# A change to a kernel

A Trainium2 kernel in raw Bass. Each change is traced through the code before it is run; then its result is given, and at the end why.

## The inputs

From the reference program:

~~~python
kernel_name = 'mk_vit_tower_postln_d1_tok_img1024_r4_bcb6dd'
~~~

The reference program's inputs, by name, type and shape:

~~~text
x: float32 [16, 3, 96, 96]
L0_tok_W: float32 [256, 768]
L0_tok_b: float32 [256]
L0_tok_cls_token: float32 [1, 1, 256]
L0_tok_pos_embedding: float32 [1, 37, 256]
L0_attn_ln1_g: float32 [256]
L0_attn_ln1_b: float32 [256]
L0_attn_ln2_g: float32 [256]
L0_attn_ln2_b: float32 [256]
L0_attn_q_U: float32 [256, 16, 48]
L0_attn_q_V: float32 [16, 48, 16]
L0_attn_q_b: float32 [16, 16]
L0_attn_k_U: float32 [256, 16, 48]
L0_attn_k_V: float32 [16, 48, 16]
L0_attn_k_b: float32 [16, 16]
L0_attn_v_U: float32 [256, 16, 48]
L0_attn_v_V: float32 [16, 48, 16]
L0_attn_v_b: float32 [16, 16]
L0_attn_out_U: float32 [256, 192]
L0_attn_out_V: float32 [192, 256]
L0_attn_out_b: float32 [256]
L0_attn_fc1_U: float32 [256, 128]
L0_attn_fc1_V: float32 [128, 1024]
L0_attn_fc1_b: float32 [1024]
L0_attn_fc2_U: float32 [1024, 128]
L0_attn_fc2_V: float32 [128, 256]
L0_attn_fc2_b: float32 [256]
L0_ffn_gate_w: float32 [15, 256]
L0_ffn_fc1_w: float32 [15, 512, 256]
L0_ffn_fc1_b: float32 [15, 512]
L0_ffn_geglu_mult: float32 [15, 256]
L0_ffn_fc2_w: float32 [15, 256, 256]
L0_ffn_fc2_b: float32 [15, 256]
L0_ffn_s_fc1_w: float32 [1024, 256]
L0_ffn_s_fc1_b: float32 [1024]
L0_ffn_s_geglu_mult: float32 [512]
L0_ffn_s_fc2_w: float32 [256, 512]
L0_ffn_s_fc2_b: float32 [256]
~~~

## The kernel

This version passes the check below. Parts that the changes do not touch are left out, as marked.

~~~python
from contextlib import ExitStack
import numpy as np
import concourse.bass as bass
from concourse import mybir
F32 = mybir.dt.float32
BF16 = mybir.dt.bfloat16
I32 = mybir.dt.int32
U32 = mybir.dt.uint32
ACT = mybir.ActivationFunctionType
ALU = mybir.AluOpType
AX = mybir.AxisListType
P = 128
B, CH, IMG, PATCH = 16, 3, 96, 16
NPATCH = (IMG // PATCH) ** 2
S = NPATCH + 1
T = B * S
# ... lines 17 to 20 left out
D = 256
DC = D // P
KP = CH * PATCH * PATCH // P
EC = 256 + B * NPATCH
# ... lines 25 to 34 left out
E, TOPK, F, FS = 15, 3, 256, 512
NS = FS // F
NE = NS + E
FC = F // P
W1C, W2C = DC * 2 * F, FC * D
WC = W1C + W2C
# ... lines 41 to 48 left out
TT = 5
# ... lines 50 to 57 left out
SUM_BANK = (6, 7, 5, 4, 3)
WARMS = 9
# ... lines 60 to 69 stand in the diff
NSUM = (T + SUMS - 1) // SUMS
SUM_LAST = T - (NSUM - 1) * SUMS
YC = PC * (TT - 1)
# ... lines 73 to 81 stand in the diff
ROWS_AHEAD = 4
LESS_TO = (3, 6, 9, E)
# ... lines 84 to 86 left out
def _col(n):
    global _v
    _v += n
    return _v - n
C_TOKB, C_POS, C_CLS = _col(DC), _col(DC * S), _col(DC)
C_LN1G, C_LN1B, C_LN2G, C_LN2B = _col(DC), _col(DC), _col(DC), _col(DC)
C_QB, C_KB, C_VB = _col(DC), _col(DC), _col(DC)
C_FC1B, C_RES = _col(FIC), _col(2 * DC)
NVEC = _v
_v = 0
# ... lines 97 to 103 stand in the diff
C_TILE_TM = _col(NT)
C_COL = _col(TOPK * TT)
NRTE = _v
def vit_tower_kernel(nc, embed, vecs, csts, vrows, ut, out_u, out_v, fc1_u, fc1_v, fc2_u, fc2_v,
                     gate, shared, experts, mults, bias1, rtes, b2, out, comb_dram, x_dram, y_dram):
    ctx = ExitStack()
    with ctx:
        def sb(name, shape, dt=F32):
            return ctx.enter_context(nc.sbuf_tensor(name, shape, dt))
        def sem(name):
            return ctx.enter_context(nc.semaphore(name))
# ... lines 115 to 117 left out
        pt_mem, tw_mem = emb_mem[:, 0:KP * B * NPATCH], emb_mem[:, KP * B * NPATCH:KP * EC]
# ... lines 119 to 137 left out
        wres = sb("wres", [P, E * WC])
# ... lines 139 to 153 left out
        fac_mem = sb("fac_mem", [P, ROWS_AHEAD * 2 * F])
# ... lines 155 to 200 left out
        mult = sb("mult", [P, E * FC])
        rte = sb("rte", [P, NRTE])
        tri_bf = sb("tri_bf", [P, P], BF16)
        ones_bf = sb("ones_bf", [P, P], BF16)
# ... lines 205 to 212 stand in the diff
        picked = sb("picked", [P, 2, TOPK * TT])
        pick_i = sb("pick_i", [P, TOPK * TT], I32)
        within_i = sb("within_i", [P, TOPK * TT], I32)
        low_bits = sb("low_bits", [P, TOPK * TT], I32)
        tm_t = sb("tm_t", [P, TOPK * TT])
# ... lines 218 to 225 stand in the diff
        stats = sb("stats", [P, TT, 6])
        moments = sb("moments", [P, TT, 2])
        dev = sb("dev", [P, 3, TT])
        hm = pt_mem[:, 0:FIC * HT].rearrange("p (f t) -> p f t", f=FIC)
# ... lines 230 to 235 left out
        hot_tile = hot_mem[:, TOPK * TT * 4 * NT:TOPK * TT * 5 * NT].rearrange("p (q i) -> p q i", q=TOPK * TT)
        mix_at = NXG * D + WC
        mix_end = mix_at + PC * (TT - 1) * SUMS
        mix = emb_mem[0:KS, mix_at:mix_end].rearrange("p (j t s) -> p j t s", j=PC, t=TT - 1)
# ... lines 240 to 246 stand in the diff
        xT = cT_mem[:, 0:2 * D].rearrange("p (a c s) -> p a c s", a=2, c=DC)
        aT = cT_mem[:, 2 * D:4 * D].rearrange("p (a f s) -> p a f s", a=2, f=FC)
        gel_r = h1_mem[:, 0:2 * F].rearrange("p (a f) -> p a f", a=2)
        a_r = fac_mem[:, 0:NAR * F].rearrange("p (a f) -> p a f", a=NAR)
        rows_st = ln_mem[:, 0:TT * D].rearrange("p (t d) -> p t d", t=TT)
        ys = ln_mem[:, TT * D:(TT + NYS) * D].rearrange("p (i d) -> p i d", i=NYS)
        f2u_mem = f2u[:, :, :].rearrange("p f r -> p (f r)")
        h3_mem = h3[:, :, :].rearrange("p c t -> p (c t)")
# ... lines 255 to 271 stand in the diff
        ld_mlp = sem("ld_mlp")
        ld_sh = [sem(f"ld_sh{e}") for e in range(NS)]
        ld_w = [sem(f"ld_w{j}") for j in range(EARLY // 2)]
# ... lines 275 to 281 stand in the diff
        emb_mm, emb_done = sem("emb_mm"), sem("emb_done")
# ... lines 283 to 299 left out
        xr_mm, xr_out = sem("xr_mm"), sem("xr_out")
# ... lines 301 to 307 stand in the diff
        fin_mm, fin_st, fin, fin_sd, fin_rs, fin_out = (
# ... lines 309 to 347 left out
        def less_first(pool, e):
# ... lines 349 to 351 left out
            for c in range(DC):
                nc.gpsimd.tensor_tensor(w1(e, c), w1(e, c), row, ALU.subtract).then_inc(less_done, 1)
        def all_scaled(eng):
            eng.wait_ge(scaled, FC * (NS + MULT_POOL))
            eng.wait_ge(scaled_a, FC * (E - MULT_POOL))
        def rows_written(eng):
            for j in range(NYS):
                eng.wait_ge(st_y[j], 16 * ((NT - 1 - j) // NYS + 1))
            eng.wait_ge(y2_mm, NT)
# ... lines 361 to 371 left out
        def _(sp):
            sp.dma_start(tw_sb[:, 0], embed[:, 0, 0:D]).then_inc(ld_emb[0], 16)
            sp.dma_start(pt_sb[:, 0], embed[:, 0, D:EC]).then_inc(ld_pt, 16)
            for k in range(1, KP):
                sp.dma_start(emb[:, k], embed[:, k]).then_inc(ld_emb[k], 16)
            sp.dma_start(vec[:, :], vecs).then_inc(ld_vec, 16)
            sp.dma_start(cst[:, :], csts).then_inc(ld_cst, 16)
            sp.dma_start(fac_mem[:, 0:3 * DC * RB * DH], vrows).then_inc(ld_vr, 16)
# ... lines 380 to 406 left out
            sp.dma_start(rte[:, :], rtes).then_inc(ld_rte, 16)
# ... lines 408 to 428 left out
            sp.dma_start(x_dram[(TT - 1) * P:T, :], rows_st[0:LAST, TT - 1]).then_inc(st_x, 16)
            sp.wait_ge(init_done, 7)
# ... lines 431 to 437 left out
            for q in range(4):
                rows = comb_dram.rearrange("e (t q c) -> e t q c", q=4, c=32)[:, :, q, :]
# ... lines 440 to 452 stand in the diff
                read_rows(nc.sync, t)
# ... lines 454 to 462 left out
        def _(pool):
# ... lines 464 to 495 left out
            def turn(p, par, ahead):
# ... lines 497 to 514 left out
            def sums(n):
                pool.wait_ge(op_done, DC * (n + 1))
                pool.tensor_tensor(half(hs, n), xc[:, n], half(h1, n), ALU.add).then_inc(sum_done, 1)
# ... lines 518 to 528 left out
            pool.tensor_copy(tri_bf[:, :], rte[:, C_TRI:C_TRI + P]).then_inc(tri_done, 1)
# ... lines 530 to 569 left out
        def _(act):
# ... lines 571 to 641 left out
            def turn(p, par, ahead):
# ... lines 643 to 697 left out
            def unit(k, u, e, n):
# ... lines 699 to 702 left out
                nc.scalar.activation(gel[:, j], ps[:, 4 + 2 * j, 0:HT], ACT.Gelu,
                                     bias=stage[:, e, WC + j:WC + j + 1]).then_inc(gel_done, 1)
# ... lines 705 to 713 left out
            def tile_in(i):
                act.wait_ge(xt_mm, i + 1)
                if i >= 2:
                    act.wait_ge(f1_mm, i - 1)
                nc.scalar.activation(xT[:, i % 2].rearrange("p c s -> p (c s)"),
                                     ps[:, 6 + i % 2, 0:D], ACT.Copy).then_inc(xt_done, 1)
            def gate(i):
                act.wait_ge(f1_mm, i + 1)
                if i >= 2:
                    act.wait_ge(a_done, i - 1)
                nc.scalar.activation(gel_r[:, i % 2], ps[:, 4 + i % 2, F:2 * F], ACT.Gelu).then_inc(ge_done, 1)
            def tile_out(i):
                act.wait_ge(y2_mm, i + 1)
# ... lines 727 to 732 left out
            for j in range(0, NT, 2):
# ... lines 734 to 737 left out
                for i in range(j + 2, min(j + 4, NT)):
                    if j:
# ... lines 740 to 746 stand in the diff
                t = TILES_OUT[i]
# ... lines 748 to 762 left out
        def _(dve):
            nc.vector.memset(fill[:, :], 0.0).then_inc(init_done, 1)
            nc.vector.memset(eps_t[:, :], EPS).then_inc(init_done, 1)
# ... lines 766 to 770 left out
            def centre_chunk(k):
                dve.wait_ge(ld_emb[k], 16)
                nc.vector.tensor_reduce(tw_sum[:, k:k + 1], tw_sb[:, k], AX.X, ALU.add).then_inc(tw_cen, 1)
                dve.wait_ge(tw_cen, 2 * k + 1)
                nc.vector.scalar_tensor_tensor(tw_sb[:, k], tw_sum[:, k:k + 1].to_broadcast([P, D]), -1.0 / D,
                                               tw_sb[:, k], ALU.mult, ALU.add).then_inc(tw_cen, 1)
            centre_chunk(0)
            nc.vector.memset(comb[:, :, :], 1.0).then_inc(init_done, 1)
            nc.vector.memset(lg[:, :, :], -BIG).then_inc(init_done, 1)
# ... lines 780 to 787 stand in the diff
                dve.wait_ge(ld_vec, 16)
                pos = vec[:, C_POS:C_POS + DC * S].rearrange("p (c s) -> p c s", c=DC)
                nc.vector.tensor_tensor(place_b[:, :, 1:S], pos[:, :, 1:S],
                                        vec[:, C_TOKB:C_TOKB + DC].unsqueeze(2).to_broadcast([P, DC, NPATCH]),
                                        ALU.add).then_inc(place_done, 1)
                nc.vector.tensor_tensor(place_b[:, :, 0], pos[:, :, 0], vec[:, C_CLS:C_CLS + DC],
                                        ALU.add).then_inc(place_done, 1)
                nc.vector.tensor_copy(place_b[:, :, S:S + 2], vec[:, C_RES:C_RES + 2 * DC].rearrange("p (c v) -> p c v", c=DC)) \
                    .then_inc(place_done, 1)
            def centre_biases():
                dve.wait_ge(mean_mm, 1)
                nc.vector.tensor_tensor(place_b[:, :, :], place_b[:, :, :],
                                        ps[:, 6, 0:S + 2].unsqueeze(1).to_broadcast([P, DC, S + 2]),
                                        ALU.subtract).then_inc(place_done, 1)
# ... lines 802 to 805 left out
            for at in (0, QB):
                nc.vector.tensor_copy(ident_bf[at:at + QB, :], cst[at:at + QB, C_ID + at:C_ID + at + S]).then_inc(init_done, 1)
            nc.vector.tensor_copy(caus_bf[:, :].rearrange("p (h s) -> p h s", h=HC),
                                  cst[:, C_CAUS:C_CAUS + S].unsqueeze(1).to_broadcast([P, HC, S])).then_inc(init_done, 1)
            for u in range(2):
                nc.vector.tensor_copy(v3[:, u, :, DH], cst[0:G3 * S, C_HEAD:C_HEAD + H]).then_inc(init_done, 1)
            centre_biases()
            dve.wait_ge(place_done, 4)
            for n in range(NH):
                nc.vector.tensor_copy(xc[:, n].rearrange("p c (b s) -> p c b s", b=HB)[:, :, :, 0],
                                      place_b[:, :, 0:1].to_broadcast([P, DC, HB])).then_inc(emb_done, 1)
            for n in range(NH):
                for c in range(DC):
                    dve.wait_ge(emb_mm, 2 * n + c + 1)
                    nc.vector.tensor_tensor(
# ... lines 821 to 823 left out
                        ALU.add).then_inc(emb_done, 1)
            def centre_weights():
                dve.wait_ge(ld_out, 32)
                nc.vector.tensor_reduce(w_sum[0:RO, 0:2], ov_sb[:, :, :], AX.X, ALU.add).then_inc(w_cen, 1)
                dve.wait_ge(ld_mlp, 96)
                nc.vector.tensor_reduce(w_sum[:, 2:3], f2v[:, :], AX.X, ALU.add).then_inc(w_cen, 1)
                dve.wait_ge(w_cen, 1)
                nc.vector.scalar_tensor_tensor(
                    ov_sb[:, :, :], w_sum[0:RO, 0:2].unsqueeze(2).to_broadcast([RO, 2, D]), -1.0 / D, ov_sb[:, :, :],
                    ALU.mult, ALU.add).then_inc(w_cen, 1)
                dve.wait_ge(w_cen, 2)
                nc.vector.scalar_tensor_tensor(
                    f2v[:, :], w_sum[:, 2:3].to_broadcast([P, D]), -1.0 / D, f2v[:, :],
                    ALU.mult, ALU.add).then_inc(w_cen, 1)
# ... lines 838 to 881 left out
            def keys_out(n):
                for c in range(DC):
                    g = 6 * n + 2 + c
                    dve.wait_ge(pr_mm, g + 1)
                    nc.vector.tensor_scalar(kT[:, c, n * HT:(n + 1) * HT], ps[:, PROJ_BANK[g], 0:HT],
                                            vec[:, C_KB + c:C_KB + c + 1], None, ALU.add).then_inc(k_done, 1)
            def by_head(par):
                return ps[0:QROWS, 2 * par:2 * par + 2, 0:HC * S].rearrange("p c (h s) -> p c h s", h=HC)
            def maxima(p, par):
                dve.wait_ge(s_mm, p + 1)
                nc.vector.tensor_reduce(mx[0:QROWS, par].rearrange("p (c h) -> p c h", c=DC), by_head(par),
                                        AX.X, ALU.max).then_inc(s_max, 1)
            def centred(p, par):
# ... lines 895 to 897 left out
                nc.vector.tensor_tensor(
                    dsc[0:QROWS, par].rearrange("p (c h) s -> p c h s", c=DC), by_head(par),
                    mx[0:QROWS, par].rearrange("p (c h) -> p c h", c=DC).unsqueeze(3)
                    .to_broadcast([QROWS, DC, HC, S]), ALU.subtract).then_inc(s_cen, 1)
# ... lines 902 to 916 left out
            def attention_out(n, chunks=(0, 1)):
                for c in chunks:
                    dve.wait_ge(op_mm, 2 * n + c + 1)
                    nc.vector.scalar_tensor_tensor(
                        h1[:, c, n * HT:(n + 1) * HT], ps[:, OP_BANK[n] + c, 0:HT],
                        res_b[:, c, 0:1],
                        xc[:, n, c], ALU.add, ALU.add).then_inc(op_done, 1)
            def context(p):
# ... lines 925 to 930 left out
                nc.vector.tensor_tensor(
                    cx[0:QROWS], sums[:, :, 0:DH],
                    rsm[0:QROWS, par].unsqueeze(2).to_broadcast([QROWS, H, DH]), ALU.mult).then_inc(cx_done, 1)
            def turn(p, par, ahead):
# ... lines 935 to 949 left out
            def mlp_out(n):
                for c in range(DC):
                    dve.wait_ge(mo_mm, 2 * n + c + 1)
                    nc.vector.scalar_tensor_tensor(
                        hs[:, c, n * HT:(n + 1) * HT], ps[:, MO_BANK + c, 0:HT], res_b[:, c, 1:2],
                        hs[:, c, n * HT:(n + 1) * HT], ALU.add, ALU.add).then_inc(mo_done, 1)
            def z1_out(n):
                dve.wait_ge(z1_mm, n + 1)
                nc.vector.tensor_scalar(z1[:, n], ps[:, n, 0:HT], z_b[:, 0:1], None, ALU.add).then_inc(z1_done, 1)
# ... lines 959 to 983 left out
            flat = mask[:, 0:TT].rearrange("p t e -> p (t e)")
            def select():
# ... lines 986 to 991 left out
                nc.vector.memset(top[:, :, TOPK:8], BIG).then_inc(top_done, 1)
# ... lines 993 to 997 left out
                nc.vector.scalar_tensor_tensor(
                    mask[:, 0:TT], rep[:, :, 0:E], -BIG / 2,
                    rte[:, C_VALID:C_VALID + TT * E].rearrange("p (t e) -> p t e", t=TT),
                    ALU.is_lt, ALU.mult).then_inc(mask_done, 1)
            def order():
# ... lines 1003 to 1008 stand in the diff
            def softmax_end():
                dve.wait_ge(gt_exp, 1)
                link(nc.vector.tensor_reduce(g1[:, :], lg[:, :, 0:E], AX.X, ALU.add))
# ... lines 1012 to 1018 left out
            def weigh():
# ... lines 1020 to 1026 left out
                nc.vector.tensor_tensor(comb[:, :, NS:NE], rep[:, :, 0:E],
                                        g1[:, :].unsqueeze(2).to_broadcast([P, TT, E]), ALU.mult).then_inc(comb_done, 1)
# ... lines 1029 to 1031 left out
            def choose_weights():
                pick_of(1, comb[:, :, NS:NE])
                dve.wait_ge(rt, RT_END + TOPK)
                reduce_pick(1, pick_done)
            def pick_of(v, of):
                for q in range(TOPK):
                    nc.vector.scalar_tensor_tensor(
                        pick[:, v, q].rearrange("p (t e) -> p t e", t=TT),
                        rank[:, :].rearrange("p (t e) -> p t e", t=TT), q + 1.0, of,
                        ALU.is_equal, ALU.mult).then_inc(rt, 1)
            def reduce_pick(v, done):
# ... lines 1043 to 1106 stand in the diff
                    nc.vector.tensor_tensor(hot_val[:, :, v], hot_tile[:, :, :],
                                            rte[:, of:of + nq].unsqueeze(2).to_broadcast([P, nq, NT]),
                                            ALU.mult).then_inc(rt, 1)
            def places_hot(k):
                nc.vector.tensor_tensor(hot[:, k * TT:(k + 1) * TT],
                                        place[:, 1, k * TT:(k + 1) * TT].unsqueeze(2).to_broadcast([P, TT, P]),
# ... lines 1113 to 1127 stand in the diff
                nc.vector.tensor_copy(tab[:, :, :].rearrange("p v i -> p (v i)"), tabs[:, NT:4 * NT]).then_inc(tab_out, 1)
                dve.wait_ge(tab_out, 1)
                nc.vector.tensor_tensor(gather_i[:, :], tabs[:, 0:NT], tab[:, 0], ALU.add).then_inc(idx_done, 1)
                nc.vector.scalar_tensor_tensor(tab[:, 1], tabs[:, 0:NT], float(YC), tab[:, 1],
                                               ALU.mult, ALU.add).then_inc(tab_out, 1)
                dve.wait_ge(tab_out, 2)
                nc.vector.tensor_tensor(tab[:, 1], tab[:, 1], tab[:, 2], ALU.add).then_inc(tab_out, 1)
# ... lines 1135 to 1137 left out
            def routing(k):
# ... lines 1139 to 1146 left out
                if k == 4:
                    for q in range(TOPK):
                        places_hot(q)
                if k == 5:
                    tables()
# ... lines 1152 to 1157 stand in the diff
                dve.wait_ge(gel_done, k + 1)
                if n == 1 and u < 3:
                    dve.wait_ge(y_mm, u + 1)
                nc.vector.scalar_tensor_tensor(
                    a_sh[:, u] if u < 3 else a_late[:, n * HT:(n + 1) * HT], ps[:, 5 + 2 * j, 0:HT], stage[:, e, WC + FC + j:WC + FC + j + 1], gel[:, j],
                    ALU.add, ALU.mult).then_inc(t1_done, 1)
                routing(k)
            shared_units(unit)
            def add_input(n):
                for c in range(DC):
                    dve.wait_ge(y_mm, 3 * (n + 1))
                    nc.vector.tensor_tensor(hs[:, c, n * HT:(n + 1) * HT], ps[:, 2 * n + c, 0:HT],
                                            h3[:, c, n * HT:(n + 1) * HT], ALU.add).then_inc(y_done, 1)
            add_input(0)
            add_input(1)
            def gated(i):
# ... lines 1174 to 1176 left out
                if i >= NAR:
                    dve.wait_ge(at_mm, i - NAR + 1)
                nc.vector.tensor_tensor(a_r[:, i % NAR], ps[:, 4 + i % 2, 0:F], gel_r[:, i % 2],
                                        ALU.mult).then_inc(a_done, 1)
            def gated_in(i):
                dve.wait_ge(at_mm, i + 1)
                if i >= 2:
                    dve.wait_ge(y2_mm, i - 1)
                nc.vector.tensor_copy(aT[:, i % 2].rearrange("p f s -> p (f s)"),
                                      ps[:, 2 + i % 2, 0:F]).then_inc(at_done, 1)
# ... lines 1187 to 1193 left out
            def mixing_last(j):
                rows = slice(SUMS * j, SUMS * (j + 1))
                nc.vector.tensor_tensor(
                    mix_last[:, j],
# ... lines 1198 to 1208 stand in the diff
                if j == 2:
# ... lines 1210 to 1212 left out
                if 4 <= j < 4 + 2 * PC:
                    for k in range(TOPK):
                        mixing((j - 4) // 2, k)
# ... lines 1216 to 1221 stand in the diff
                rows = P if t < TT - 1 else LAST
# ... lines 1223 to 1226 left out
            def last_scale(i):
# ... lines 1228 to 1235 left out
                else:
                    nc.vector.tensor_scalar(rows_st[0:rows, t], ps[0:rows, SUM_BANK[t], 0:D], moments[0:rows, t, 0:1],
                                            dev[0:rows, 1, t:t + 1], ALU.subtract, ALU.mult).then_inc(last_done, 1)
# ... lines 1239 to 1244 left out
        def _(pe):
# ... lines 1246 to 1284 left out
            pe.wait_ge(init_done, 1)
            keep_clock(7, 12)
            for k in range(KP):
                if k == 0:
                    pe.wait_ge(ld_pt, 16)
# ... lines 1290 to 1364 left out
            projection(6)
# ... lines 1366 to 1372 stand in the diff
            pe.wait_ge(cmp_done, 4)
# ... lines 1374 to 1400 left out
            def turn(p, par, ahead):
# ... lines 1402 to 1524 left out
            def slot_table():
                for q in range(TOPK * TT):
# ... lines 1527 to 1533 stand in the diff
            def down(n, u):
# ... lines 1535 to 1593 left out
            def lower_expert(i):
                at = column(i)
# ... lines 1596 to 1605 stand in the diff
                    pe.wait_ge(a_done, i - 1)
# ... lines 1607 to 1614 stand in the diff
                    for rows, weights in weights_1(i, c):
                        last = mm(ps[rows, 4 + i % 2, :], xT[:, i % 2, c, rows], weights, c == 0, c == DC - 1)
                last.then_inc(f1_mm, 1)
            def gated_transposed(i):
                pe.wait_ge(a_done, i + 1)
                if i == 0:
                    pe.wait_ge(y_done, NH * DC)
                if i >= 2:
                    pe.wait_ge(at_done, i - 1)
                for f in range(FC):
                    last = nc.tensor.transpose(ps[:, 2 + i % 2, f * P:(f + 1) * P], a_r[:, i % NAR, f * P:(f + 1) * P], ident)
# ... lines 1626 to 1631 stand in the diff
                    for rows, weights in weights_2(i, f):
                        last = mm(ps[rows, i % 2, 0:D], aT[:, i % 2, f, rows], weights, f == 0, f == FC - 1)
                last.then_inc(y2_mm, 1)
                del lower[i]
            pe.wait_ge(own_done, 1)
# ... lines 1637 to 1640 left out
            for j in range(0, NT, 2):
# ... lines 1642 to 1650 left out
                for i in range(max(j - 2, 0), j):
# ... lines 1652 to 1659 stand in the diff
            for t in range(TT):
# ... lines 1661 to 1679 left out
            pe.wait_ge(mix_done, TOPK * PC + NSUM - YC)
# ... lines 1681 to 1692 left out
def kernel(**inputs):
# ... lines 1694 to 1734 left out
    w1 = np.concatenate([sw1, a["ffn_fc1_w"]])
    w2 = np.concatenate([sw2, a["ffn_fc2_w"]])
    b1 = np.concatenate([sb1, a["ffn_fc1_b"]])
    mult = np.concatenate([a["ffn_s_geglu_mult"].reshape(NS, F), a["ffn_geglu_mult"]])
# ... lines 1739 to 1745 left out
    arrays["experts"] = np.concatenate([np.concatenate(weights(e), axis=1) for e in range(NS, NE)])
    arrays["mults"] = np.concatenate([columns(mult[e]) for e in range(NS, NE)], axis=1)
    arrays["bias1"] = b1[NS:]
    e_, q_ = np.arange(E), np.arange(TOPK * TT)
# ... lines 1750 to 1757 stand in the diff
        np.where(c_ < YC, c_, TOPK * (c_ - YC) + q_ // TT)], axis=1).astype(f32)
    arrays["b2"] = np.concatenate([a["ffn_s_fc2_b"][None], np.zeros((NS - 1, D), f32), a["ffn_fc2_b"]])
    arrays = {k: np.ascontiguousarray(v) for k, v in arrays.items()}
# ... lines 1761 to 1769 left out
~~~

## The check

Each version is built for the chip and then run in the instruction-level simulator with its race detector on. The run must end, and the outputs must be finite and agree with the reference within bounds. A version can fail by a data race, a semaphore race, a deadlock, NaN or inf, wrong values, a read of memory that it has not written, or a refusal by the build. The simulator fills memory that was never written with NaN and refuses most reads of bytes that still belong to an earlier tile. The race detector takes semaphore waits and drains, with what follows from them, as order. Queue order serves between TensorE's matmuls and transposes, except in the row-tile case below; on another engine it does not order a compute instruction's write after an earlier compute instruction's read, whatever the distance. It also counts as data races, when nothing orders them, two engines on one PSUM bank and 32-partition quadrant, reads included; two matmuls from different row tiles of one tiling mode into one bank and quadrant; and two Pool instructions in which different Q7 cores both read or both write the same 16 partitions, the cores being counted from each operand's start partition. A wait on an engine's compute instruction covers its earlier compute instructions. Most reads of SBUF or PSUM bytes last written under another tensor's name are refused, padding included.

## Change 1, to the kernel above

~~~diff
--- before.py
+++ after.py
@@ -60,10 +60,14 @@
 LOG_COLS = 32
 NEWTON = 3
 BIG = 3e38
-TM = 64
-PT = P // TM
-NT = ((T * TOPK - E) // TM + E + PT - 1) // PT
+TM, TQ = 64, 32
+PT, PQ = P // TM, P // TQ
+QUARTERS = (T * TOPK - E) // TQ + E
+NT = (QUARTERS + PQ - 1) // PQ
 NTT = NT * PT
+NB = max(QUARTERS - E - PT * NT, E)
+NPAIR = (NB + 1) // 2
+assert NB + E <= PT * NT
 SUMS = 32
 PC = P // SUMS
 KS = TOPK * SUMS
@@ -73,9 +77,11 @@
 YROWS = NT * P + P * YC
 TILES_OUT = (0, 1, 4, 2, 3)
 HELD = TOPK * (NSUM - YC)
-NCOPY = NT - E
-NOVER = NTT - E
-RT_END = 28
+COLUMNS = (10, 11, 12, 13, 0, 14, 1, 15, 2, 16, 3, 17, 4, 5, 6, 7, 8, 9)
+assert sorted(COLUMNS) == list(range(NT))
+AT = [COLUMNS.index(n) for n in range(NPAIR)]
+W1_PAIRS, W2_PAIRS = 3, 4
+RT_END = 42
 NXG = 6
 NYS = 4
 NAR = 4
@@ -97,7 +103,7 @@
 C_ID, C_BLK, C_GRP, C_CAUS, C_ROWS, C_HEAD = _col(P), _col(HR), _col(DC * G3), _col(S), _col(RB * 4), _col(H)
 NCST = _v
 _v = 0
-C_TRI, C_IOTA, C_TILE, C_128E, C_CA = _col(P), _col(P), _col(NTT), _col(E), _col(E)
+C_TRI, C_IOTA, C_TILE, C_128E, C_CA = _col(P), _col(P), _col(NT + NB), _col(E), _col(E)
 C_VALID, C_RESET, C_INV = _col(TT * E), _col(TT * E), _col(TOPK * TT)
 C_PLACE, C_FIRST = _col(1), _col(TOPK * TT)
 C_DST, C_DUMP = _col(TOPK * TT), _col(NT)
@@ -205,8 +211,10 @@
         zrow = sb("zrow", [P, D])
         mask = sb("mask", [P, TT + 1, E], BF16)
         rank = sb("rank", [P, TT * E])
-        over = sb("over", [P, 5, E])
-        over_i = sb("over_i", [P, E], I32)
+        over = sb("over", [P, 11, E])
+        over_i = sb("over_i", [P, 3, E], I32)
+        pairs2 = sb("pairs2", [P, 1])
+        odd_t = sb("odd_t", [P, TT * E])
         slot = sb("slot", [P, TT * E])
         jump = sb("jump", [P, TT * E])
         pick = pair_mem[:, 0:2 * TOPK * TT * E].rearrange("p (v q n) -> p v q n", v=2, q=TOPK)
@@ -218,8 +226,9 @@
         start_t = sb("start_t", [P, TOPK * TT])
         place = sb("place", [P, 2, TOPK * TT])
         upper = sb("upper", [P, TOPK * TT])
-        owner_f = sb("owner_f", [P, NOVER])
-        owner_i = sb("owner_i", [P, NOVER], I32)
+        owner_f = sb("owner_f", [P, NT + NB])
+        owner_i = sb("owner_i", [P, NT + NB], I32)
+        wrap = sb("wrap", [P, NB])
         tab = sb("tab", [P, 3, NT])
         gather_i = sb("gather_i", [P, NT], U32)
         dest_i = sb("dest_i", [P, NT], U32)
@@ -240,7 +249,8 @@
         mix_last = emb_mem[KS:P, mix_end:mix_end + PC * TOPK * SUMS].rearrange("p (j k s) -> p j k s", j=PC, k=TOPK)
         y_sums = y_dram[NT * P:YROWS, :].rearrange("(p c) d -> p c d", p=P)
         owner_at = NXG * D + TOPK * TT * P // 2
-        owner = pt_mem[:, owner_at:owner_at + NOVER * E].rearrange("p (i e) -> p i e", e=E)
+        owner = pt_mem[:, owner_at:owner_at + NT * E].rearrange("p (i e) -> p i e", e=E)
+        owner_b = pt_mem[:, owner_at + NT * E:owner_at + (NT + 2 * NB) * E].rearrange("p (i e) -> p i e", e=2 * E)
         a_sh = xn_mem[:, 0:3 * HT].rearrange("p (u t) -> p u t", u=3)
         a_late = h1_mem[:, 2 * F:2 * F + T]
         gel = h0_mem[:, 0:2 * HT].rearrange("p (j t) -> p j t", j=2)
@@ -255,17 +265,18 @@
         copy_w1 = [stage_mem[:, 0:W1C], stage_mem[:, WC:WC + W1C], pt_mem[:, NXG * D:NXG * D + W1C],
                    f1v[:, 0:W1C], xn_mem[:, 0:W1C], h0_mem[:, 0:W1C]]
         copy_w2 = [stage_mem[:, W1C:WC], h3_mem[:, W2C:2 * W2C], pt_mem[:, NXG * D + W1C:NXG * D + WC],
-                   f2u_mem[:, 0:W2C], f2u_mem[:, W2C:2 * W2C], h3_mem[:, 0:W2C]]
+                   f2u_mem[:, 0:W2C], f2u_mem[:, W2C:2 * W2C], h3_mem[:, 0:W2C],
+                   fac_mem[:, NAR * F:NAR * F + W2C], fac_mem[:, NAR * F + W2C:NAR * F + 2 * W2C]]
         yr = wres[:, 0:YC * D].rearrange("p (c d) -> p c d", c=YC)
         def w1(e, c):
             return wres[:, bass.ds(e * WC + c * 2 * F, 2 * F)]
         def w2(e, f):
             return wres[:, bass.ds(e * WC + W1C + f * D, D)]
         def column(i):
-            return (i + NCOPY) % NT
+            return COLUMNS[i]
         ps = ctx.enter_context(nc.psum_tensor("ps", [P, 8, 512], F32))
-        ld_emb = [sem(f"ld_emb{k}") for k in range(KP)]
-        ld_pt = sem("ld_pt")
+        ld_chunk = [sem(f"ld_chunk_then_copy{k}") for k in range(KP + 1)]
+        ld_emb, ld_pt = ld_chunk[0:KP], ld_chunk[KP]
         ld_cst, ld_vec, ld_out = sem("ld_cst"), sem("ld_vec"), sem("ld_out_w")
         ld_qkv = [sem(f"ld_qkv{i}") for i in range(3)]
         ld_vr, vx_done, spread_done = sem("ld_vr"), sem("vx_done"), sem("spread_done")
@@ -275,7 +286,9 @@
         ld_rte = sem("ld_rte")
         ld_xg = [sem(f"ld_xg{j}") for j in range(NXG)]
         ld_y = [sem(f"ld_y{t}") for t in range(TT - 1)]
-        ld_c17, ld_copy = sem("ld_c17"), sem("ld_copy")
+        ld_c17 = sem("ld_c17")
+        ld_cw1, ld_cw2 = ld_chunk[0:W1_PAIRS], ld_chunk[W1_PAIRS:W1_PAIRS + W2_PAIRS]
+        cw1_done, cw2_done = sem("cw1_done"), sem("cw2_done")
         st_comb, st_out, st_x = sem("st_comb"), sem("st_out"), sem("st_x")
         st_y = [sem(f"st_y{j}") for j in range(NYS)]
         init_done, tri_done = sem("init_done"), sem("tri_done")
@@ -301,7 +314,6 @@
         mix_done, last_done, st_zero = sem("mix_done"), sem("last_done"), sem("st_zero")
         mask_done, pos_mm, comb_done, rt, hot_done, pick_done = (
             sem(n) for n in ("mask_done", "pos_mm", "comb_done", "route", "hot_done", "pick_done"))
-        rt_init = sem("route_init")
         own_done, tab_mm, tab_out, idx_done = sem("own_done"), sem("tab_mm"), sem("tab_out"), sem("idx_done")
         xt_mm, xt_done, f1_mm, ge_done, a_done = (sem(n) for n in ("xt_mm", "xt_done", "f1_mm", "ge_done", "a_done"))
         at_mm, at_done, y2_mm, ys_done = sem("at_mm"), sem("at_done"), sem("y2_mm"), sem("ys_done")
@@ -440,13 +452,18 @@
                 sp.dma_start(rows, combT[32 * q:32 * q + NE, :, :]).then_inc(st_comb, 16)
             sp.wait_ge(st_comb, 64)
             sp.dma_start(comb17[:, :], comb_dram[:, 0:T]).then_inc(ld_c17, 16)
-            sp.wait_ge(own_done, 1)
+            sp.wait_ge(own_done, 2)
             all_scaled(sp)
-            for k in range(NCOPY):
-                e = sp.value_load(owner_i[0:1, NT + k:NT + k + 1], min_val=0, max_val=E - 1)
-                sp.wait_ge(f1_mm, 2 * k + 1)
-                sp.dma_start(copy_w1[k], wres[:, bass.ds(e * WC, W1C)]).then_inc(ld_copy, 16)
-                sp.dma_start(copy_w2[k], wres[:, bass.ds(e * WC + W1C, W2C)]).then_inc(ld_copy, 16)
+            sp.wait_ge(f1_mm, 1)
+            for n in range(NPAIR):
+                e = sp.value_load(owner_i[0:1, NT + 2 * n:NT + 2 * n + 1], min_val=0, max_val=E - 1)
+                if n >= W1_PAIRS:
+                    sp.wait_ge(f1_mm, AT[n - W1_PAIRS] + 1)
+                sp.dma_start(copy_w1[2 * (n % W1_PAIRS)], wres[:, bass.ds(e * WC, W1C)]).then_inc(ld_cw1[n % W1_PAIRS], 16)
+                if n >= W2_PAIRS:
+                    sp.wait_ge(y2_mm, AT[n - W2_PAIRS] + 1)
+                sp.dma_start(copy_w2[2 * (n % W2_PAIRS)], wres[:, bass.ds(e * WC + W1C, W2C)]) \
+                    .then_inc(ld_cw2[n % W2_PAIRS], 16)
             sp.wait_ge(st_zero, 16)
             rows_written(sp)
             for t in range(TT - 1):
@@ -740,7 +757,7 @@
                         tile_in(i)
                 for i in range(max(j - 4, 0), max(j - 2, 0)):
                     tile_out(i)
-            for i in range(NT - 3, NT):
+            for i in range(NT - 4, NT):
                 tile_out(i)
             warm(ACT.Sqrt)
             def last_sd(i):
@@ -780,8 +797,8 @@
             nc.vector.memset(mask[:, :, :], 0.0).then_inc(init_done, 1)
             nc.vector.memset(ones_bf[:, :], 1.0).then_inc(init_done, 1)
             nc.vector.memset(zrow[:, :], 0.0).then_inc(init_done, 1)
-            nc.vector.memset(low_bits[:, :], TM - 1).then_inc(rt_init, 1)
-            nc.vector.memset(tm_t[:, :], float(TM)).then_inc(rt_init, 1)
+            nc.vector.memset(low_bits[:, :], TM - 1).then_inc(init_done, 1)
+            nc.vector.memset(tm_t[:, :], float(TM)).then_inc(init_done, 1)
             for k in range(1, KP):
                 centre_chunk(k)
             def place_biases():
@@ -1003,6 +1020,8 @@
                 dve.wait_ge(mask_done, 1)
                 nc.vector.tensor_tensor_scan(rank[:, :], rte[:, C_RESET:C_RESET + TT * E], flat, 0.0,
                                              ALU.mult, ALU.add).then_inc(rt, 1)
+                dve.wait_ge(rt, 1)
+                nc.vector.tensor_tensor(rank[:, :], rank[:, :], flat, ALU.mult).then_inc(rt, 1)
             def softmax_start():
                 link(nc.vector.tensor_tensor(lg[:, :, 0:E], lg[:, :, 0:E], top[:, :, 0:1].to_broadcast([P, TT, E]),
                                              ALU.subtract))
@@ -1043,64 +1062,78 @@
                 nc.vector.tensor_reduce(picked[:, v, :],
                                         pick[:, v, :, :].rearrange("p q (t e) -> p (q t) e", t=TT),
                                         AX.X, ALU.add).then_inc(done, 1)
+            counts, upto, before, ends = (over[:, i:i + 2] for i in (0, 2, 4, 6))
+            far, odd_far, least = (over[:, i] for i in (8, 9, 10))
             def slots():
-                held, extra, upto, before, far = (over[:, i] for i in range(5))
                 posn = ps[:, 3, 0:(TT + 1) * E]
+                places = posn[:, 0:TT * E].rearrange("p (t e) -> p t e", t=TT)
                 dve.wait_ge(pos_mm, 1)
-                nc.vector.tensor_scalar(over_i[:, :], posn[:, TT * E:], float(TM - 1), None, ALU.add).then_inc(rt, 1)
-                nc.vector.tensor_tensor(slot[:, :].rearrange("p (t e) -> p t e", t=TT),
-                                        posn[:, 0:TT * E].rearrange("p (t e) -> p t e", t=TT),
+                nc.vector.tensor_scalar(over_i[:, 0], posn[:, TT * E:], 1.0, -1.0, ALU.max, ALU.add).then_inc(rt, 1)
+                nc.vector.tensor_tensor(slot[:, :].rearrange("p (t e) -> p t e", t=TT), places,
                                         rte[:, C_128E:C_128E + E].unsqueeze(1).to_broadcast([P, TT, E]),
                                         ALU.add).then_inc(rt, 1)
                 dve.wait_ge(rt, 3)
-                nc.vector.tensor_scalar(over_i[:, :], over_i[:, :], TM.bit_length() - 1, None,
+                nc.vector.tensor_scalar(over_i[:, 1], over_i[:, 0], TM.bit_length() - 1, None,
                                         ALU.arith_shift_right).then_inc(rt, 1)
-                dve.wait_ge(rt, 4)
-                nc.vector.scalar_tensor_tensor(extra, over_i[:, :], 1.0, rte[:, C_VALID:C_VALID + E],
-                                               ALU.max, ALU.subtract).then_inc(rt, 1)
-                dve.wait_ge(rt, 5)
-                nc.vector.tensor_tensor_scan(upto, extra, zrow[:, 0:E], 0.0, ALU.add, ALU.add).then_inc(rt, 1)
+                nc.vector.tensor_scalar(over_i[:, 2], over_i[:, 0], TQ.bit_length() - 1, 1,
+                                        ALU.arith_shift_right, ALU.bitwise_and).then_inc(rt, 1)
                 dve.wait_ge(rt, 6)
-                nc.vector.tensor_tensor(before, upto, extra, ALU.subtract).then_inc(rt, 1)
+                nc.vector.tensor_copy(counts, over_i[:, 1:3]).then_inc(rt, 1)
                 dve.wait_ge(rt, 7)
-                nc.vector.scalar_tensor_tensor(far, before, float(TM), rte[:, C_CA:C_CA + E],
+                nc.vector.tensor_tensor_scan(upto.rearrange("p v e -> p (v e)"), rte[:, C_RESET:C_RESET + 2 * E],
+                                             counts.rearrange("p v e -> p (v e)"), 0.0, ALU.mult, ALU.add).then_inc(rt, 1)
+                nc.vector.tensor_scalar(least, counts[:, 0], float(TM), TQ - 0.5, ALU.mult, ALU.add).then_inc(rt, 1)
+                dve.wait_ge(rt, 8)
+                nc.vector.tensor_tensor(before, upto, counts, ALU.subtract).then_inc(rt, 1)
+                nc.vector.tensor_scalar(pairs2[:, :], upto[:, 0, E - 1:E], float(NT), 2.0, ALU.max, ALU.mult).then_inc(rt, 1)
+                dve.wait_ge(rt, 9)
+                nc.vector.tensor_tensor(odd_t[:, :].rearrange("p (t e) -> p t e", t=TT), places,
+                                        least.unsqueeze(1).to_broadcast([P, TT, E]), ALU.is_gt).then_inc(rt, 1)
+                dve.wait_ge(rt, 10)
+                nc.vector.scalar_tensor_tensor(far, before[:, 0], float(TM), rte[:, C_CA:C_CA + E],
                                                ALU.mult, ALU.add).then_inc(rt, 1)
-                dve.wait_ge(rt, 8)
+                nc.vector.scalar_tensor_tensor(odd_far, upto[:, 0], -2.0, before[:, 1], ALU.mult, ALU.add).then_inc(rt, 1)
+                dve.wait_ge(rt, 13)
                 nc.vector.scalar_tensor_tensor(
-                    jump[:, :].rearrange("p (t e) -> p t e", t=TT),
-                    posn[:, 0:TT * E].rearrange("p (t e) -> p t e", t=TT), TM - 0.5,
+                    jump[:, :].rearrange("p (t e) -> p t e", t=TT), places, TQ - 0.5,
                     far.unsqueeze(1).to_broadcast([P, TT, E]), ALU.is_gt, ALU.mult).then_inc(rt, 1)
-                dve.wait_ge(rt, 9)
+                dve.wait_ge(rt, 14)
+                nc.vector.tensor_scalar(odd_far, odd_far, pairs2[:, 0:1], float(TQ), ALU.add, ALU.mult).then_inc(rt, 1)
+                dve.wait_ge(rt, 15)
                 nc.vector.tensor_tensor(slot[:, :], slot[:, :], jump[:, :], ALU.add).then_inc(rt, 1)
-                dve.wait_ge(rt, 10)
-                nc.vector.tensor_tensor(jump[:, :], slot[:, :], flat, ALU.mult).then_inc(rt, 1)
+                dve.wait_ge(rt, 16)
+                nc.vector.tensor_tensor(odd_t[:, :].rearrange("p (t e) -> p t e", t=TT),
+                                        odd_t[:, :].rearrange("p (t e) -> p t e", t=TT),
+                                        odd_far.unsqueeze(1).to_broadcast([P, TT, E]), ALU.mult).then_inc(rt, 1)
+                dve.wait_ge(rt, 18)
+                nc.vector.tensor_tensor(slot[:, :], slot[:, :], odd_t[:, :], ALU.add).then_inc(rt, 1)
             def choose():
-                dve.wait_ge(rt, 11)
-                pick_of(0, jump[:, :].rearrange("p (t e) -> p t e", t=TT))
-                dve.wait_ge(rt, 14)
+                dve.wait_ge(rt, 19)
+                pick_of(0, slot[:, :].rearrange("p (t e) -> p t e", t=TT))
+                dve.wait_ge(rt, 22)
                 reduce_pick(0, rt)
-                dve.wait_ge(rt, 15)
+                dve.wait_ge(rt, 23)
                 nc.vector.tensor_tensor(pick_i[:, :], picked[:, 0], rte[:, C_INV:C_INV + TOPK * TT],
                                         ALU.add).then_inc(rt, 1)
-                dve.wait_ge(rt_init, 2)
-                dve.wait_ge(rt, 16)
+                dve.wait_ge(init_done, 9)
+                dve.wait_ge(rt, 24)
                 nc.vector.tensor_tensor(within_i[:, :], pick_i[:, :], low_bits[:, :], ALU.bitwise_and).then_inc(rt, 1)
                 nc.vector.scalar_tensor_tensor(upper[:, :], pick_i[:, :], NT * TM - 0.5, tm_t[:, :],
                                                ALU.is_ge, ALU.mult).then_inc(rt, 1)
-                dve.wait_ge(rt, 17)
+                dve.wait_ge(rt, 25)
                 nc.vector.tensor_tensor(start_t[:, :], pick_i[:, :], within_i[:, :], ALU.subtract).then_inc(rt, 1)
-                dve.wait_ge(rt, 18)
+                dve.wait_ge(rt, 26)
                 nc.vector.tensor_tensor(place[:, 1], within_i[:, :], upper[:, :], ALU.add).then_inc(rt, 1)
-                dve.wait_ge(rt, 19)
+                dve.wait_ge(rt, 27)
                 nc.vector.scalar_tensor_tensor(place[:, 0], upper[:, :], -float(NT), start_t[:, :],
                                                ALU.mult, ALU.add).then_inc(rt, 1)
             nq = TOPK * TT
             def groups_hot():
-                dve.wait_ge(rt, 21)
+                dve.wait_ge(rt, 29)
                 nc.vector.tensor_tensor(hot_tile[:, :, :], place[:, 0].unsqueeze(2).to_broadcast([P, nq, NT]),
                                         rte[:, C_TILE_TM:C_TILE_TM + NT].unsqueeze(1).to_broadcast([P, nq, NT]),
                                         ALU.is_equal).then_inc(rt, 1)
-                dve.wait_ge(rt, 22)
+                dve.wait_ge(rt, 30)
                 nc.vector.tensor_scalar(hot_val[:, :, 0], hot_tile[:, :, :], rte[:, C_PLACE:C_PLACE + 1], None,
                                         ALU.mult).then_inc(rt, 1)
                 for v, of in ((1, C_FIRST), (2, C_DST), (3, C_COL)):
@@ -1113,15 +1146,30 @@
                                         rte[:, C_IOTA:C_IOTA + P].unsqueeze(1).to_broadcast([P, TT, P]),
                                         ALU.is_equal).then_inc(hot_done, 1)
             def owners():
-                upto = over[:, 2]
-                nc.vector.tensor_tensor(owner[:, :, :], upto.unsqueeze(1).to_broadcast([P, NOVER, E]),
-                                        rte[:, C_TILE:C_TILE + NOVER].unsqueeze(2).to_broadcast([P, NOVER, E]),
+                nc.vector.tensor_tensor(owner[:, :, :], upto[:, 0].unsqueeze(1).to_broadcast([P, NT, E]),
+                                        rte[:, C_TILE:C_TILE + NT].unsqueeze(2).to_broadcast([P, NT, E]),
                                         ALU.is_le).then_inc(rt, 1)
-                dve.wait_ge(rt, 27)
-                nc.vector.tensor_reduce(owner_f[:, :], owner[:, :, :], AX.X, ALU.add).then_inc(rt, 1)
+                dve.wait_ge(rt, 35)
+                nc.vector.tensor_reduce(owner_f[:, 0:NT], owner[:, :, :], AX.X, ALU.add).then_inc(rt, 1)
+                dve.wait_ge(rt, 36)
+                nc.vector.tensor_scalar(owner_i[:, 0:NT], owner_f[:, 0:NT], E - 1.0, None,
+                                        ALU.min).then_inc(own_done, 1)
+            def owners_copied():
+                nc.vector.tensor_scalar(ends[:, 0], upto[:, 0], 2.0, None, ALU.mult).then_inc(rt, 1)
+                nc.vector.tensor_scalar(ends[:, 1], upto[:, 1], pairs2[:, 0:1], None, ALU.add).then_inc(rt, 1)
+                dve.wait_ge(rt, 38)
+                nc.vector.tensor_tensor(owner_b[:, :, :],
+                                        ends.rearrange("p v e -> p (v e)").unsqueeze(1).to_broadcast([P, NB, 2 * E]),
+                                        rte[:, C_TILE + NT:C_TILE + NT + NB].unsqueeze(2).to_broadcast([P, NB, 2 * E]),
+                                        ALU.is_le).then_inc(rt, 1)
+                dve.wait_ge(rt, 39)
+                nc.vector.tensor_reduce(owner_f[:, NT:], owner_b[:, :, :], AX.X, ALU.add).then_inc(rt, 1)
+                dve.wait_ge(rt, 40)
+                nc.vector.tensor_scalar(wrap[:, :], owner_f[:, NT:], E - 0.5, -float(E), ALU.is_ge, ALU.mult).then_inc(rt, 1)
+                dve.wait_ge(rt, 41)
+                nc.vector.tensor_tensor(wrap[:, :], wrap[:, :], owner_f[:, NT:], ALU.add).then_inc(rt, 1)
                 dve.wait_ge(rt, RT_END)
-                nc.vector.tensor_scalar(owner_i[:, :], owner_f[:, :], E - 1.0, None,
-                                        ALU.min).then_inc(own_done, 1)
+                nc.vector.tensor_scalar(owner_i[:, NT:], wrap[:, :], E - 1.0, None, ALU.min).then_inc(own_done, 1)
             def tables():
                 dve.wait_ge(tab_mm, 1)
                 tabs = ps[:, 3, 0:4 * NT]
@@ -1152,6 +1200,8 @@
                 if k == 6:
                     owners()
                     softmax_start()
+                if k == 7:
+                    owners_copied()
             def unit(k, u, e, n):
                 j = u % 2
                 dve.wait_ge(x_mm, k + 1)
@@ -1198,11 +1248,49 @@
                     cst[rows, C_ID + SUMS * j:C_ID + SUMS * (j + 1)].unsqueeze(1).to_broadcast([SUMS, TOPK, SUMS]),
                     picked[rows, 1].rearrange("p (k t) -> p k t", t=TT)[:, :, TT - 1:TT].to_broadcast([SUMS, TOPK, SUMS]),
                     ALU.mult).then_inc(mix_done, 1)
+            def first_copied(n):
+                if n == 0:
+                    dve.wait_ge(own_done, 2)
+                    all_scaled(dve)
+                e = dve.value_load(owner_i[0:1, NT + 2 * n + 1:NT + 2 * n + 2], min_val=0, max_val=E - 1)
+                dve.wait_ge(f1_mm, AT[n - W1_PAIRS] + 1 if n >= W1_PAIRS else 1)
+                for c in range(DC):
+                    nc.vector.tensor_copy(copy_w1[2 * (n % W1_PAIRS) + 1][:, c * 2 * F:(c + 1) * 2 * F],
+                                          w1(e, c)).then_inc(cw1_done, 1)
+                odd[n] = e
+            def second_copied(n):
+                if n >= W2_PAIRS:
+                    dve.wait_ge(y2_mm, AT[n - W2_PAIRS] + 1)
+                nc.vector.tensor_copy(copy_w2[2 * (n % W2_PAIRS) + 1],
+                                      wres[:, bass.ds(odd[n] * WC + W1C, W2C)]).then_inc(cw2_done, 1)
+                del odd[n]
+            odd = {}
+            def copies(turn):
+                if turn < 4:
+                    first_copied(turn)
+                if 1 <= turn <= 4:
+                    second_copied(turn - 1)
+                if turn == 4:
+                    first_copied(4)
+                    first_copied(5)
+                if turn == 5:
+                    second_copied(4)
+                    first_copied(6)
+                    second_copied(5)
+                if turn == 6:
+                    first_copied(7)
+                    second_copied(6)
+                    first_copied(8)
+                if turn == 7:
+                    second_copied(7)
+                if turn == 8:
+                    second_copied(8)
             for j in range(0, NT, 2):
                 for i in range(j, min(j + 2, NT)):
                     gated(i)
                 for i in range(max(j - 2, 0), j):
                     gated_in(i)
+                copies(j // 2)
                 if j == 0:
                     softmax_end()
                     weigh()
@@ -1216,6 +1304,7 @@
                 if j == 4 + 2 * PC:
                     for k in range(NSUM - YC):
                         mixing_last(k)
+            gated_in(NT - 2)
             gated_in(NT - 1)
             def last_norm(i):
                 t = TILES_OUT[i]
@@ -1366,7 +1455,7 @@
             projection(7)
             pe.wait_ge(vt_done, 2)
             staged_for_scores(0)
-            pe.wait_ge(init_done, 12)
+            pe.wait_ge(init_done, 14)
             scores(0, 0)
             projection(8)
             projection(9)
@@ -1527,7 +1616,7 @@
                     if q % TT == 0:
                         pe.wait_ge(hot_done, q // TT + 1)
                     if q == 0:
-                        pe.wait_ge(rt, 26)
+                        pe.wait_ge(rt, 34)
                     last = mm(ps[:, 3, 0:4 * NT], hot[:, q],
                               hot_val[:, q].rearrange("p v i -> p (v i)"), q == 0, q == TOPK * TT - 1)
                 last.then_inc(tab_mm, 1)
@@ -1596,10 +1685,18 @@
                 lower[i] = pe.value_load(owner_i[0:1, at:at + 1], min_val=0, max_val=E - 1)
             def weights_1(i, c):
                 yield slice(0, TM), w1(lower[i], c)
-                yield slice(TM, P), w1(i, c) if i < E else copy_w1[i - E][:, c * 2 * F:(c + 1) * 2 * F]
+                n = column(i)
+                for h in range(PT):
+                    v = PT * n + h
+                    yield slice(TM + TQ * h, TM + TQ * (h + 1)), \
+                        copy_w1[2 * (n % W1_PAIRS) + h][:, c * 2 * F:(c + 1) * 2 * F] if v < NB else w1(min(v - NB, E - 1), c)
             def weights_2(i, f):
                 yield slice(0, TM), w2(lower[i], f)
-                yield slice(TM, P), w2(i, f) if i < E else copy_w2[i - E][:, f * D:(f + 1) * D]
+                n = column(i)
+                for h in range(PT):
+                    v = PT * n + h
+                    yield slice(TM + TQ * h, TM + TQ * (h + 1)), \
+                        copy_w2[2 * (n % W2_PAIRS) + h][:, f * D:(f + 1) * D] if v < NB else w2(min(v - NB, E - 1), f)
             def first(i):
                 pe.wait_ge(xt_done, i + 1)
                 if i >= 2:
@@ -1607,8 +1704,11 @@
                 if i == 0:
                     pe.wait_ge(ld_rte, 48)
                     all_scaled(pe)
-                if i == E:
-                    pe.wait_ge(ld_copy, 32 * NCOPY)
+                n = column(i)
+                if n < NPAIR:
+                    pe.wait_ge(ld_cw1[n % W1_PAIRS], 16 * (n // W1_PAIRS + 2))
+                    if PT * n + 1 < NB:
+                        pe.wait_ge(cw1_done, DC * (n + 1))
                 if i == 0:
                     pe.wait_ge(idx_done, 1)
                 for c in range(DC):
@@ -1626,6 +1726,11 @@
                 last.then_inc(at_mm, 1)
             def second(i):
                 pe.wait_ge(at_done, i + 1)
+                n = column(i)
+                if n < NPAIR:
+                    pe.wait_ge(ld_cw2[n % W2_PAIRS], 16 * (n // W2_PAIRS + 2))
+                    if PT * n + 1 < NB:
+                        pe.wait_ge(cw2_done, n + 1)
                 if i >= 2:
                     pe.wait_ge(ys_done, i - 1)
                 for f in range(FC):
@@ -1652,8 +1757,10 @@
                     gated_transposed(i)
                 for i in range(max(j - 4, 0), max(j - 2, 0)):
                     second(i)
+            second(NT - 4)
+            gated_transposed(NT - 2)
+            second(NT - 3)
             gated_transposed(NT - 1)
-            second(NT - 3)
             second(NT - 2)
             second(NT - 1)
             pe.wait_ge(ld_c17, 16)
@@ -1750,8 +1857,9 @@
     token = (q_ % TT)[None, :] * P + p
     c_ = token // SUMS
     arrays["rtes"] = np.concatenate([
-        p < np.arange(P)[None, :], np.tile(np.arange(P), (P, 1)), np.tile(np.arange(NTT), (P, 1)),
-        np.tile(TM * (NOVER + e_), (P, 1)), np.tile(-TM * (NOVER + 1 + e_), (P, 1)),
+        p < np.arange(P)[None, :], np.tile(np.arange(P), (P, 1)),
+        np.tile(np.concatenate([np.arange(NT), PT * NT + np.arange(NB)]), (P, 1)),
+        np.tile(TQ * (PT * NT + NB + e_), (P, 1)), np.tile(-TQ * (PT * NT + NB + 1 + e_), (P, 1)),
         np.repeat(np.arange(TT)[None, :] * P + p < T, E, axis=1), np.tile(np.tile(e_ > 0, TT), (P, 1)),
         np.where(token < T, 0, 2 * NTT * TM), p % SUMS, P * (q_ % TT)[None, :] + p // SUMS * SUMS,
         np.where(c_ < YC, NT * P + SUMS * YC * (q_ // TT)[None, :], NT * P + KS * YC), P * np.arange(NT)[None, :] + p, np.tile(TM * np.arange(NT), (P, 1)),
~~~

### Trace

1. Diff, in order.
- Constants: TQ=32, QUARTERS, NT, NB, NPAIR, COLUMNS, AT, RT_END=42.
- C_TILE width becomes NT+NB.
- New or resized buffers: over, over_i, pairs2, odd_t, owner_f/owner_i, wrap, owner_b in pt_mem.
- copy_w2 gains two fac_mem slices.
- ld_chunk semaphores are shared by the embed loads and the copies; cw1_done and cw2_done are new.
- SP copies the even quarters, with f1_mm and y2_mm waits.
- ACT tail range changes; two memsets move to init_done.
- DVE: masked rank, slots, choose, owners, owners_copied, copies(turn), gated_in tail.
- PE: waits 14 and 34, three column slices per matmul, copy waits, new tail order.
- rtes constants.

2. Numbers. T=16·37=592 and T·TOPK=1776. QUARTERS=1761//32+15=70, NT=73//4=18, NTT=36, NB=max(70-15-36,15)=19, NPAIR=10. NB+E=34≤36. COLUMNS is a permutation of 0..17. AT = 4,6,8,10,12,13,14,15,16,17.

3. Is the slot arithmetic right? For a place ≥32, slot = place+32(55+e)+64·before-32(56+e) = place-32+64·before. For the odd quarter, 32·(pairs2+before_odd-2·upto) is added, which lands at quarter pairs2+before_odd. Quarters 36+v map to tile v//2, half v%2, which matches `v = PT * n + h`. The largest slot is 32·69+31=2239, below 2304. `wrap` subtracts 15 once all pair ends have passed. The values agree.

4. Do the rt counts match? order gives 1,2. slots gives 3,4 then 5,6; counts 7; upto 8, least 9; before 10, pairs2 11; odd_t 12; far 13, odd_far 14; jump 15; 16; 17; 18; 19. The picks give 20–22, reduce 23, pick_i 24, within 25, upper 26, start 27, place 28 and 29. hot_tile is 30 and hot_val 31–34. owners takes 35,36 and owners_copied 37–42. Each wait covers its operands, and PE's `pe.wait_ge(rt, 34)` and RT_END=42 fit. The posn reads of bank 3 (3, 4, 12 and 15) finish before PE rewrites that bank after 34.

5. init_done: the two memsets take places 8 and 9 if the left-out lines add none before them. `dve.wait_ge(init_done, 9)` and the 12→14 change agree with that, and SP's 7 is still met by zrow.

6. Space: owner_at=1536+960=2496, and owner_b ends at 2496+56·15=3336, within pt_mem's 6·576=3456. mix starts at 3072 and overlaps owner_b. DVE writes mix only from j=4, after `dve.wait_ge(own_done, 2)` in first_copied(0). fac_mem is 4·512=2048 columns and the new slices end at 1024+1024=2048.

7. Row slices 0:64, 64:96 and 96:128 are output partitions with K=128, so they are column tiles in separate quadrants. The Trainium skill's PSUM page says `first_mm` clears only the quadrants written, so the three interleaved groups do not disturb each other.

8. Reused semaphores: ld_chunk[0] holds 16 from the embed load. Copies n=0,3,6,9 bring it to 32,48,64,80, matching `16 * (n // W1_PAIRS + 2)`. SP issues n+3 only after f1_mm shows the turn that waited for n, so two increments do not overlap. SP's own_done and f1_mm waits come after the printed DVE and PE embed waits.

9. DVE copies against PE, by turn (j/2).
- Turn 0: first_copied(0) needs f1_mm 1; used by first(4).
- Turn 3: first_copied(3) needs f1_mm 5, already met because gated(7) waited for 8; used by first(10).
- Turn 6: first_copied(7) needs 13, second_copied(6) needs y2_mm 9, first_copied(8) needs 14. PE's j=12 trip supplies first(13) and second(8).
- Turn 8: second_copied(8) needs y2_mm 13, but it comes after gated(17).
The DVE waits alone make no cycle.

10. h3_mem is overwritten by second_copied(0) in turn 1. gated_in(0) has just waited for at_mm 1, and PE issued that transpose after `pe.wait_ge(y_done, NH * DC)`. That orders the add_input reads first.

11. SP's single stream against PE. Each n issues in order: wait f1_mm, W1 DMA, wait y2_mm, W2 DMA. Could an early n's W2 wait hold back a later n's W1?
- n=5's W1 (for first(13), j=12) follows n=4's wait y2_mm ≥ AT[0]+1=5. second(4) runs at j=8, so it is met.
- n=7's W1 (for first(15), j=14) follows n=6's wait y2_mm ≥ AT[2]+1=9. second(8) runs at j=12, so it is met.
- n=8's W1 (for first(16), j=16) follows n=7's wait y2_mm ≥ AT[3]+1=11. second(10) runs at j=14, so it is met.
- n=9's W1 (for first(17), j=16) follows n=8's wait y2_mm ≥ AT[4]+1=13. That needs second(12).

12. When does second(12) run? The loop has `for i in range(max(j - 4, 0), max(j - 2, 0)): second(i)`. At j=14 it runs 10 and 11, so y2_mm is 12. At j=16 it runs 12 and 13, at the end of the trip. Where first(16) and first(17) are called is left out (1642–1650). The printed rest of the loop body holds only gated_transposed and second, and no call to first follows in the tail. So first(17) stands before second(12) in PE's stream. DVE's order, gated(j) before gated_in(j-2), agrees.

13. The wait inside first(17): column(17)=9<10, so `pe.wait_ge(ld_cw1[n % W1_PAIRS], 16 * (n // W1_PAIRS + 2))` is ld_chunk[0] ≥ 80. After n=6 it holds 64, and only n=9's DMA adds the last 16. SP is stopped before it at `sp.wait_ge(y2_mm, AT[n - W2_PAIRS] + 1)` with n=8, value 13. PE is stopped before second(12). No other engine increments either count: the DVE copies use cw1_done and cw2_done, and y2_mm comes only from `last.then_inc(y2_mm, 1)` in second. The cycle depends on neither data nor timing.

14. Remaining places: the PE tail (second 14, gt 16, second 15, gt 17), gated_in(16),(17) and tile_out(14..17) are mutually consistent but are not reached. The xn_mem copy for n=2 now starts at f1_mm ≥ 1. It relies on the shared down matmuls standing before first(0), in lines left out.

15. Weighing: the arithmetic, counts and space hold. The certain fault is the circular wait between SP (y2_mm 13) and PE (ld_chunk[0] 80) at j=16. A race through the left-out lines is only a possibility. The forecast is a deadlock.

Verdict before the run: it deadlocks (chance of passing: 5 in 100).

### Result

The version deadlocked.

~~~text
DeadlockException: Deadlock detected!
simulate(): machine quiescent with 5 timeline(s) still parked — deadlock:
  Core 0: PE waits for SP, SP waits for PE.
  Core 0: PE is stuck at I-4236 (FusedRegOps, just before kernel.py:338): ld_chunk_then_copy0 (Sem100) is 64 and must be >= 80. SP I-379 (DMACopy, kernel.py:462) would add 16, but comes 6 instructions after I-4120, where SP is stuck.
  Core 0: SP is stuck at I-4120 (FusedRegOps, just before kernel.py:465): y2_mm (Sem223) is 12 and must be >= 13. PE I-3907 (Matmult, kernel.py:338) would add 1, but comes 23 instructions after I-4236, where PE is stuck; 5 more instructions would add to it.
  Core 0: PL is stuck at I-704 (RegisterMove, just before kernel.py:570): ys_done (Sem224) is 12 and must be >= 13. ACT I-1150 (Activation, kernel.py:746) would add 1, but comes 3 instructions after I-1146, where ACT is stuck; 5 more instructions would add to it.
  Core 0: ACT is stuck at I-1146 (EventSemaphore, just before kernel.py:741): f1_mm (Sem218) is 17 and must be >= 18. PE I-3877 (Matmult, kernel.py:338) would add 1, but comes 7 instructions after I-4236, where PE is stuck.
  Core 0: DVE is stuck at I-2023 (EventSemaphore, just before kernel.py:1229): ge_done (Sem219) is 17 and must be >= 18. ACT I-1147 (Activation, kernel.py:741) would add 1, but comes 1 instruction after I-1146, where ACT is stuck.
~~~

## Trying a fix

Step 13 found it: PE is stuck with `ld_chunk_then_copy0` at 64 of 80, SP with `y2_mm` at 12 of 13. A repair must issue W1 of `n` = 9 before W2 of `n` = 8; letting every W2 trail by one pair keeps all waits.

~~~diff
--- before.py
+++ after.py
@@ -456,13 +456,19 @@
             all_scaled(sp)
             sp.wait_ge(f1_mm, 1)
-            for n in range(NPAIR):
-                e = sp.value_load(owner_i[0:1, NT + 2 * n:NT + 2 * n + 1], min_val=0, max_val=E - 1)
-                if n >= W1_PAIRS:
-                    sp.wait_ge(f1_mm, AT[n - W1_PAIRS] + 1)
-                sp.dma_start(copy_w1[2 * (n % W1_PAIRS)], wres[:, bass.ds(e * WC, W1C)]).then_inc(ld_cw1[n % W1_PAIRS], 16)
-                if n >= W2_PAIRS:
-                    sp.wait_ge(y2_mm, AT[n - W2_PAIRS] + 1)
-                sp.dma_start(copy_w2[2 * (n % W2_PAIRS)], wres[:, bass.ds(e * WC + W1C, W2C)]) \
-                    .then_inc(ld_cw2[n % W2_PAIRS], 16)
+            even = {}
+            for n in range(NPAIR + 1):
+                if n < NPAIR:
+                    even[n] = sp.value_load(owner_i[0:1, NT + 2 * n:NT + 2 * n + 1], min_val=0, max_val=E - 1)
+                    if n >= W1_PAIRS:
+                        sp.wait_ge(f1_mm, AT[n - W1_PAIRS] + 1)
+                    sp.dma_start(copy_w1[2 * (n % W1_PAIRS)], wres[:, bass.ds(even[n] * WC, W1C)]) \
+                        .then_inc(ld_cw1[n % W1_PAIRS], 16)
+                m = n - 1
+                if m >= W2_PAIRS:
+                    sp.wait_ge(y2_mm, AT[m - W2_PAIRS] + 1)
+                if m >= 0:
+                    sp.dma_start(copy_w2[2 * (m % W2_PAIRS)], wres[:, bass.ds(even[m] * WC + W1C, W2C)]) \
+                        .then_inc(ld_cw2[m % W2_PAIRS], 16)
+                    del even[m]
             sp.wait_ge(st_zero, 16)
             rows_written(sp)
~~~

W1 of `n` = 9 now follows W2 of 7, whose `y2_mm` 11 comes from second(10) at j=14; its own wait is `f1_mm` 15. W2 of 8 and 9 need 13 and 14, both before second(16). Earlier W2 copies wait at most for `f1_mm` of turns already issued. Two expert registers live at once, a small risk. A race hidden in the unreached tail or left-out lines is the larger one. Chance of passing: 77 in 100.

The patched version passed the check.

The run confirms that the new order ends, finite, within bounds and without a reported race; the patched version was not run on a chip. The patch cures the fault and gives up some lead of the W2 copies. "A repair must issue" is too strong: with a fifth W2 buffer pair, given memory and a semaphore for it, W2 of 8 would wait only for `y2_mm` 11 and could stay ahead of W1 of 9. "wait at most for `f1_mm`" is false: W2 of 4 to 7 also wait for `y2_mm` 5, 7, 9 and 11.

## Why change 1 failed

The rule is that an in-order queue may not put a wait ahead of a copy that must land before the awaited step can run. It comes from the code's waits. Before the change, SP's copy loop waited on f1_mm alone, and each copy had a buffer of its own, so no W2 copy had to wait for second.

The waits depend on no data or timing, so a chip would hang as well (not run); the Trainium skill's page on debugging hangs names an unsatisfiable set of semaphore waits as a usual cause.

The trace in hindsight. Steps 11 to 13 decided it, and they hold. Recounting NT=18, NB=19, AT, the rt values up to 42, the buffer ends 3336 and 2048, and the wait values of steps 9 and 11 gives the same numbers.

Step 12 inferred the place of first(17), whose call is left out; the message settles it, with f1_mm at 17 and second(12)'s Matmult 23 instructions later. Step 5 (init_done counts) and step 14 (the xn_mem copy) also rested on left-out lines. The patched version keeps both unchanged and passes the check, tail included.

To carry over. When one in-order queue feeds two buffer rings freed by different consumer stages, check at every index, the last included, whether a wait for a stage stands ahead of a copy that must land before that stage can run at the awaited index. Write both engines' streams with their semaphore values up to the final index, since here the early and middle trips all pass.
